# A change to a kernel

A Trainium2 kernel in raw Bass. Each change is traced through the code before it is run; then its result is given, and at the end why.

## The inputs

From the reference program:

~~~python
kernel_name = 'mk_xattn_seq_d2_seqx_r2_5af85a'
~~~

The reference program's inputs, by name, type and shape:

~~~text
x: float32 [16, 256, 512]
ctx_1024: float32 [16, 256, 512]
L0_xattn_ln1_g: float32 [512]
L0_xattn_ln1_b: float32 [512]
L0_xattn_ln2_g: float32 [512]
L0_xattn_ln2_b: float32 [512]
L0_xattn_ln3_g: float32 [512]
L0_xattn_ln3_b: float32 [512]
L0_xattn_a1_wq: float32 [512, 512]
L0_xattn_a1_wk: float32 [512, 512]
L0_xattn_a1_wv: float32 [512, 512]
L0_xattn_a1_wo: float32 [512, 512]
L0_xattn_a1_bo: float32 [512]
L0_xattn_a2_wq: float32 [512, 512]
L0_xattn_a2_wk: float32 [512, 512]
L0_xattn_a2_wv: float32 [512, 512]
L0_xattn_a2_wo: float32 [512, 512]
L0_xattn_a2_bo: float32 [512]
L0_xattn_ff_w1: float32 [512, 4096]
L0_xattn_ff_b1: float32 [4096]
L0_xattn_ff_w2: float32 [2048, 512]
L0_xattn_ff_b2: float32 [512]
L0_xattn_d_q1: float32 [1]
L0_xattn_d_k1: float32 [1]
L0_xattn_d_v1: float32 [1]
L0_xattn_d_w1: float32 [1]
L0_xattn_d_q2: float32 [1]
L0_xattn_d_k2: float32 [1]
L0_xattn_d_v2: float32 [1]
L0_xattn_d_w2: float32 [1]
L1_xattn_ln1_w: float32 [512]
L1_xattn_ln1_b: float32 [512]
L1_xattn_ln2_w: float32 [512]
L1_xattn_ln2_b: float32 [512]
L1_xattn_Wq: float32 [512, 512]
L1_xattn_bq: float32 [512]
L1_xattn_Wk: float32 [512, 512]
L1_xattn_bk: float32 [512]
L1_xattn_Wv: float32 [512, 512]
L1_xattn_bv: float32 [512]
~~~

## The kernel

This version passes the check below. Parts that the changes do not touch are left out, as marked.

~~~python
from contextlib import ExitStack
import concourse.bass as bass
from concourse import mybir
P = 128
ALU = mybir.AluOpType
ACT = mybir.ActivationFunctionType
F32 = mybir.dt.float32
BF16 = mybir.dt.bfloat16
F32R = mybir.dt.float32r
AX_X = mybir.AxisListType.X
B, TOK, D = 16, 256, 512
TT = TOK // P
KC = D // P
H0, DH0 = 16, 32
H1, DH1 = 8, 64
FF = 2048
FC = FF // P
GROUPS = H0 // 2
EPS = 1e-5
SCALE0 = DH0 ** -0.5
SCALE1 = DH1 ** -0.5
ROUND = 12582912.0
QMIN, QMAX, WMAX = -128.0, 127.0, 255.0
NAMES = ["x", "ctx_1024"] + ["L0_xattn_" + n for n in (
# ... lines 25 to 28 left out
def build(nc, t, out):
    ctx = ExitStack()
    def sb(stack, name, shape, dt=F32):
        return stack.enter_context(nc.sbuf_tensor(name, shape, dt))
    def ps(stack, name, shape, dt=F32):
        return stack.enter_context(nc.psum_tensor(name, shape, dt))
    def sem(name):
        return ctx.enter_context(nc.semaphore(name))
    with ctx:
# ... lines 38 to 40 left out
        mid = nc.dram_tensor("mid_dram", (B, P, TT, D), F32).ap()
# ... lines 42 to 70 left out
        def load_consts(sp):
            def load(dst, src):
                sp.dma_start(dst, src).then_inc(consts_loaded, 16)
                n_consts[0] += 16
            for n, dst in cols.items():
                load(dst[:], t[n])
            load(ff_b1[:], t["ff_b1"])
            for n, dst in rows.items():
                load(dst[:], t[n].partition_broadcast(P))
            for i, n in enumerate(("d_q1", "d_k1", "d_v1", "d_w1", "d_q2", "d_k2", "d_v2", "d_w2")):
                load(deltas[:, i:i + 1], t[n].partition_broadcast(P))
        N_CONSTS = 16 * (len(cols) + 1 + 4 + 8)
        def w_view(w):
            return w.rearrange("(k p) n -> p k n", p=P)
        def ln_sems(tag):
            return {k: sem(f"{tag}_{k}") for k in ("bn_stats_done", "moments_done", "vare_done", "rstd_done",
                                                   "xhat_done")}
        def ln_stats(dve, s, src, n):
            for j in range(TT):
                nc.vector.bn_stats(bn[:, j, :], src[:, j, :]).then_inc(s["bn_stats_done"], 1)
            dve.wait_ge(s["bn_stats_done"], TT * (n + 1))
            nc.vector.memset(spacer[:], 0.0)
            for j in range(TT):
                nc.vector.bn_aggr(mv[:, j, :], bn[:, j, :]).then_inc(s["moments_done"], 1)
        def ln_rstd(pool, s, n):
            pool.wait_ge(s["moments_done"], TT * (n + 1))
            nc.gpsimd.tensor_tensor(vare[:], mv[:, :, 1], eps[:], ALU.add).then_inc(s["vare_done"], 1)
            pool.wait_ge(s["vare_done"], n + 1)
            nc.gpsimd.tensor_tensor(rstd[:], vare[:], neghalf[:], ALU.pow).then_inc(s["rstd_done"], 1)
        def ln_xhat(dve, s, src, dst, n):
            dve.wait_ge(s["rstd_done"], n + 1)
            for j in range(TT):
                nc.vector.tensor_scalar(dst[:, j, :], src[:, j, :], mv[:, j, 0:1], rstd[:, j:j + 1],
                                        ALU.subtract, ALU.mult).then_inc(s["xhat_done"], 1)
        def transpose_chunks(bank, src, j):
            for c in range(2):
                for tt in range(TT):
                    k = 2 * j + c
                    last = nc.tensor.transpose(bank[:, c * TOK + tt * P:c * TOK + (tt + 1) * P],
                                               src[:, tt, k * P:(k + 1) * P], ident[:])
            return last
        def by_channel(bank, w, xT, j):
            for c in range(2):
                m = 2 * j + c
                for k in range(KC):
                    last = nc.tensor.matmul(bank[:, c * TOK:(c + 1) * TOK], w[:, k, m * P:(m + 1) * P], xT[:, k, :],
                                            start=(k == 0), stop=(k == KC - 1))
            return last
        def by_token(bank, w, xT, j):
            for k in range(KC):
                last = nc.tensor.matmul(bank[:], xT[:, k, j * P:(j + 1) * P], w[:, k, :],
                                        start=(k == 0), stop=(k == KC - 1))
            return last
        def split_matmul(acc, lhs, rhs, start, stop):
            for i, (l, r) in enumerate(((0, 0), (0, 1), (1, 0))):
                last = nc.tensor.matmul(acc, lhs(l), rhs(r), start=(start and i == 0), stop=(stop and i == 2))
            return last
        def by_channel_split(bank, w, xT, j):
            for c in range(2):
                m = 2 * j + c
                for k in range(KC):
                    last = split_matmul(bank[:, c * TOK:(c + 1) * TOK], lambda l: w[:, l, k, m * P:(m + 1) * P],
                                        lambda r: xT[:, r, k, :], k == 0, k == KC - 1)
            return last
        def by_token_split(bank, w, xT, j):
            for k in range(KC):
                last = split_matmul(bank[:], lambda l: xT[:, l, k, j * P:(j + 1) * P], lambda r: w[:, r, k, :],
                                    k == 0, k == KC - 1)
            return last
        def affine_act(dst, bank, j, g, b, done):
            for c in range(2):
                k = 2 * j + c
                last = nc.scalar.activation(dst[:, k, :], bank[:, c * TOK:(c + 1) * TOK], ACT.Identity,
                                            bias=b[:, k:k + 1], scale=g[:, k:k + 1])
            last.then_inc(done, 1)
        def affine_dve(dst, bank, j, g, b, done):
            for c in range(2):
                k = 2 * j + c
                last = nc.vector.tensor_scalar(dst[:, k, :], bank[:, c * TOK:(c + 1) * TOK], g[:, k:k + 1],
                                               b[:, k:k + 1], ALU.mult, ALU.add)
            last.then_inc(done, 1)
        PHASE2_FILLS = {0: [("q1", 0)], 1: [("q1", 1)], 2: [("k1", 0)], 3: [("k1", 1)], 4: [("o1", 0)],
                        5: [("o1", 1)], 6: [("v1", 0)], 7: [("ctxT", 0), ("ctxT", 1), ("v1", 1)]}
        PHASE1_FILLS = {0: [("h2T", 0), ("h2T", 1), ("k2", 0)], 1: [("q2", 0)], 2: [("q2", 1)], 3: [("k2", 1)],
                        4: [("o2", 0)], 5: [("o2", 1)], 6: [("v2", 0)], 7: [("hT", 0), ("hT", 1), ("v2", 1)]}
        def without(fills, *names):
            return {g: [f for f in fs if f[0] not in names] for g, fs in fills.items()}
        def listed(*phases):
            return [f for fills in phases for g in range(GROUPS) for f in fills.get(g, [])]
        def both(*names):
            return [(n, j) for n in names for j in range(2)]
        FIRST_FILLS = without(PHASE1_FILLS, "o2")
        ORDER = {
            "first": both("hT@0", "q1@0", "k1@0", "v1@0", "ctxT", "o1", "hT@1", "q1@1", "k1@1", "v1@1")
            + listed(FIRST_FILLS),
            "loop": listed(PHASE2_FILLS, PHASE1_FILLS),
            "peeled": listed(PHASE2_FILLS, without(PHASE1_FILLS, "hT")),
            "last": listed({4: [("o1", 0)], 5: [("o1", 1)], 7: both("ctxT")}) + both("o2")
            + listed(without(PHASE1_FILLS, "hT", "o2")) + both("o2@15"),
        }
        ROUNDS = B - 3
        def bank_of(stage, name, j):
            return 1 - j if name == "q2" else j
        def fills_of(stage, bank):
            return [f for f in ORDER[stage] if bank_of(stage, *f) == bank]
        def before(stage, b, name, j):
            bank = bank_of(stage, name, j)
            n = fills_of(stage, bank).index((name, j))
            if stage != "first":
                n += len(fills_of("first", bank))
                n += len(fills_of("loop", bank)) * (b if stage == "loop" else ROUNDS)
            if stage == "last":
                n += len(fills_of("peeled", bank))
            return n
        QUANTISED = ("q1", "k1", "v1", "q2", "k2", "v2")
        def kind_of(name):
            return name.split("@")[0]
        def quantised_before(stage, b, name, j):
            def those(s):
                return [f for f in ORDER[s] if kind_of(f[0]) in QUANTISED]
            n = those(stage).index((name, j))
            if stage != "first":
                n += len(those("first")) + len(those("loop")) * (b if stage == "loop" else ROUNDS)
            if stage == "last":
                n += len(those("peeled"))
            return n
        class Phase:
            def __init__(self, a, n, stage, b, fills, q_at, v_at, o_fill=None):
                self.a, self.n, self.stage, self.b, self.fills = a, n, stage, b, fills
                self.q_at, self.v_at, self.o_fill = q_at, v_at, o_fill
            def group(self, g):
                return GROUPS * self.n + g
            def steps(self, g):
                return self.fills.get(g, [])
        def at(stage, b, name, j):
            return (stage, b, name, j)
        def phase2(stage, b, n, fills, o_stage=None):
            if stage == "loop":
                base = 18 + 12 * b
            elif stage == "peeled":
                base = 18 + 12 * ROUNDS
            else:
                base = 18 + 12 * (ROUNDS + 1) + (6 if b == B - 1 else 0)
            return Phase(1, n, stage, b, fills, (base - 4, base - 2), base,
                         (stage, b, "o2" if isinstance(b, int) and b == B - 1 else "o1", 1))
        def phase1(stage, b, n, fills):
            base = 18 + 12 * (b if stage == "loop" else ROUNDS)
            return Phase(0, n, stage, b, fills, (base + 3, base + 4), base + 6, (stage, b, "o2", 1))
        TURNED = ("hT", "h2T", "ctxT")
        def turned_before(stage, b, name, j, kinds=TURNED):
            def those(s, fills=None):
                return [f[0] for f in (ORDER[s] if fills is None else fills)
                        if f[1] == 0 and kind_of(f[0]) in TURNED]
            n = 0
            if stage != "first":
                n += len(those("first")) + len(those("loop")) * (b if stage == "loop" else ROUNDS)
            if stage == "last":
                n += len(those("peeled"))
            here = those(stage, ORDER[stage][:ORDER[stage].index((name, j))])
            while here and kind_of(here[-1]) not in kinds:
                here.pop()
            return n + len(here)
        WEIGHTS = ("a1_wq", "a1_wk", "a1_wv", "a2_wk", "a2_wq", "a2_wv")
        W_CHUNKS = len(WEIGHTS) * KC
        STAGES = 2 * TT
        FIRST_CHUNKS = 3 * KC
        P_A = Phase(0, 0, "first", 0, {7: both("ctxT")}, (3, 4), 6)
        P_B = Phase(0, 1, "first", -1, FIRST_FILLS, (9, 10), 12, ("first", 0, "o1", 1))
        P_Y = phase2("last", B - 2, 30, {4: [("o1", 0)], 5: [("o1", 1)], 7: both("ctxT")})
        P_Z = phase2("last", B - 1, 31, {})
        def round_phases(stage, b):
            two_ = phase2(stage, b, 2 * b + 2, PHASE2_FILLS)
            fills = PHASE1_FILLS if stage == "loop" else without(PHASE1_FILLS, "hT")
            one_ = phase1(stage, b, 2 * b + 3, fills)
            if stage == "loop":
                prev = Phase(0, 2 * b + 1, "loop", b - 1, PHASE1_FILLS, None, 18 + 12 * b - 6, one_.o_fill)
            else:
                prev = phase1("loop", b - 1, 2 * b + 1, PHASE1_FILLS)
            return prev, two_, one_
        with ExitStack() as one:
            rows.update({n: sb(one, "r_" + n, [P, D]) for n in ("a1_bo", "a2_bo")})
            w1 = {n: sb(one, "w_" + n, [P, 2, KC, D], F32R) for n in WEIGHTS}
            wo = [sb(one, f"w_a{i + 1}_wo", [P, KC, D]) for i in range(2)]
            x_in = sb(one, "x_in", [P, TT, D])
            ctx_in = sb(one, "ctx_in", [P, TT, D])
            x_bo = sb(one, "x_bo", [P, TT, D])
            x1 = sb(one, "x1", [P, TT, D])
            x2 = sb(one, "x2", [P, TT, D])
            xhat = sb(one, "xhat", [P, TT, D])
            turned = sb(one, "turned", [P, KC, TOK])
            hT = sb(one, "hT", [P, 2, KC, TOK], F32R)
            ctxT = sb(one, "ctxT", [P, 2, KC, TOK], F32R)
            oT = sb(one, "oT", [P, KC, TOK])
            qT = [sb(one, f"qT{i}", [P, KC, TOK], BF16) for i in range(2)]
            kT = [sb(one, f"kT{i}", [P, KC, TOK], BF16) for i in range(2)]
            vQ = [sb(one, f"vQ{i}", [P, TT, D], BF16) for i in range(2)]
            shifted = sb(one, "shifted", [P, 2, D])
            e = sb(one, "e", [P, 2, 4, TOK])
            pq = sb(one, "pq", [P, 2, 4, TOK], BF16)
            pT = sb(one, "pT", [P, 2, 2, TT, TOK], BF16)
            negmax = sb(one, "negmax", [P, 2, 4])
            bias = sb(one, "bias", [P, 2, 4])
            sums = sb(one, "sums", [P, 2, 4])
            dsum = sb(one, "dsum", [P, 2, 4])
            rsum = sb(one, "rsum", [P, 2, 4])
            round_col = sb(one, "round_col", [P, 1])
            qk_scale4 = sb(one, "qk_scale4", [P, 2, 4])
            delta_w4 = sb(one, "delta_w4", [P, 2, 4])
            S = [ps(one, f"S{i}", [P, 2, 2, TOK]) for i in range(2)]
            T = ps(one, "T", [P, 2, TT, TOK], BF16)
            O = ps(one, "O", [P, 2, TOK])
            PJ = [ps(one, f"PJ{i}", [P, 512]) for i in range(2)]
            ln = ln_sems("ln")
            w_staged = [sem(f"w_staged{i}") for i in range(STAGES)]
            w_high_done = sem("w_high_done")
            w_low_done = sem("w_low_done")
            turned_high_done = sem("turned_high_done")
            turned_low_done = sem("turned_low_done")
            wo_loaded = [sem(f"wo_loaded{i}") for i in range(2)]
            x_loaded = sem("x_loaded")
            ctx_loaded = sem("ctx_loaded")
            x_bo_done = sem("x_bo_done")
            x1_bo_done = sem("x1_bo_done")
            x2_stored = sem("x2_stored")
            pj_filled = [sem(f"pj_filled{i}") for i in range(2)]
            pj_emptied = [sem(f"pj_emptied{i}") for i in range(2)]
            clipped = sem("clipped")
            quantised = sem("quantised")
            scores_done = sem("scores_done")
            max_done = sem("max_done")
            bias_done = sem("bias_done")
            exp_done = sem("exp_done")
            dsum_done = sem("dsum_done")
            rsum_done = sem("rsum_done")
            prob_scaled = sem("prob_scaled")
            prob_quantised = sem("prob_quantised")
            prob_transposed = sem("prob_transposed")
            pT_done = sem("pT_done")
            pv_done = sem("pv_done")
            oT_done = sem("oT_done")
            def stage_of(c):
                i = c % STAGES
                return (x1 if i < TT else x2)[:, i % TT, :]
            def act_weight_high(act, c):
                act.wait_ge(w_staged[c % STAGES], 16 * (c // STAGES + 1))
                nc.scalar.copy(w1[WEIGHTS[c // KC]][:, 0, c % KC, :], stage_of(c)).then_inc(w_high_done, 1)
            def dve_weight_low(dve, c):
                dve.wait_ge(w_high_done, c + 1)
                w = w1[WEIGHTS[c // KC]]
                nc.vector.tensor_tensor(w[:, 1, c % KC, :], stage_of(c), w[:, 0, c % KC, :],
                                        ALU.subtract).then_inc(w_low_done, 1)
            def chunks_beside(g):
                n = -(-(W_CHUNKS - FIRST_CHUNKS) // GROUPS)
                return range(FIRST_CHUNKS + n * g, min(FIRST_CHUNKS + n * (g + 1), W_CHUNKS))
            def wait_filled(eng, where):
                eng.wait_ge(pj_filled[bank_of(where[0], *where[2:])], before(*where) + 1)
            def wait_emptied(eng, where):
                eng.wait_ge(pj_emptied[bank_of(where[0], *where[2:])], before(*where) + 1)
            def ln_x1(b):
                return 2 * b + 2 if not (isinstance(b, int) and b == B - 1) else 2 * b + 1
            def ln_x(b):
                return 2 * b - 1
            def wait_weight(pe, name):
                pe.wait_ge(w_low_done, KC * (WEIGHTS.index(name) + 1))
            def pe_fill(pe, where):
# ... lines 336 to 339 left out
                if not (isinstance(n, int) and n == 0):
                    pe.wait_ge(pj_emptied[bank], n)
                if kind == "hT" or kind == "h2T":
                    seq = {"hT@0": 0, "hT@1": 1, "hT": b + 3, "h2T": b + 1}[name]
                    m = 0 if name == "hT@0" else (1 if name == "hT@1" else (ln_x(seq) if kind == "hT" else ln_x1(seq)))
                    pe.wait_ge(ln["xhat_done"], TT * (m + 1))
                    ins = transpose_chunks(PJ[bank], xhat, j)
                elif kind == "ctxT":
                    seq = 0 if stage == "first" else b + 1
                    pe.wait_ge(ctx_loaded, 16 * (seq + 1))
                    ins = transpose_chunks(PJ[bank], ctx_in, j)
                elif kind in ("o1", "o2"):
                    if stage == "first":
                        done = 1
                    elif name == "o2@15":
                        done = 32
                    elif stage == "last":
                        done = 30 if kind == "o1" else 31
                    else:
                        done = 2 * b + (2 if kind == "o1" else 3)
                    pe.wait_ge(oT_done, 2 * done)
                    if stage == "first":
                        pe.wait_ge(wo_loaded[0], 16)
                    ins = by_token(PJ[bank], wo[0 if kind == "o1" else 1], oT, j)
                else:
                    from_ctx = kind in ("k2", "v2")
                    pe.wait_ge(turned_low_done, 2 * turned_before(*where, ("ctxT",) if from_ctx else ("hT", "h2T")))
                    w = "a" + kind[1] + "_w" + kind[0]
                    if stage == "first":
                        wait_weight(pe, w)
                    ins = (by_token_split if kind[0] == "v" else by_channel_split)(
                        PJ[bank], w1[w], ctxT if from_ctx else hT, j)
                ins.then_inc(pj_filled[bank], 1)
            def pe_scores(pe, ph, g):
# ... lines 374 to 409 left out
            def pe_phase(pe, ph, prev, nxt):
                for g in range(GROUPS):
                    if g + 1 < GROUPS:
                        pe_scores(pe, ph, g + 1)
                    elif nxt:
                        pe_scores(pe, nxt, 0)
                    fills = ph.steps(g)
                    for name, j in fills:
                        if kind_of(name) in ("hT", "h2T", "ctxT"):
                            pe_fill(pe, at(ph.stage, ph.b, name, j))
                    if g >= 2:
# ... lines 421 to 427 left out
                    for name, j in fills:
                        if kind_of(name) not in ("hT", "h2T", "ctxT"):
                            pe_fill(pe, at(ph.stage, ph.b, name, j))
            def pe_drain(pe, ph):
                for g in range(3):
                    if g < 2:
                        pe_transpose_probs(pe, ph, g + GROUPS - 2)
                    pe_pv(pe, ph, g + GROUPS - 3)
            def act_shift(act, where):
                stage, b, name, j = where
                bank = bank_of(stage, name, j)
                wait_filled(act, where)
                n = quantised_before(*where)
                if not (isinstance(n, int) and n < 2):
                    act.wait_ge(quantised, n - 1)
                d = DELTA[kind_of(name)]
                nc.scalar.activation(shifted[:, bank, :], PJ[bank][:], ACT.Identity, bias=round_col[:, 0:1],
                                     scale=inv[:, d:d + 1]).then_inc(pj_emptied[bank], 1)
            def parts_of(where):
                return ctxT if kind_of(where[2]) == "ctxT" else hT
            def act_transposed(act, where):
                stage, b, name, j = where
                n = turned_before(*where)
                wait_filled(act, where)
                if not (isinstance(n, int) and n == 0):
                    act.wait_ge(turned_low_done, 2 * n)
                if kind_of(name) == "ctxT":
                    nc.scalar.copy(turned[:, 0:2, :], PJ[0][:].rearrange("p (c n) -> p c n", c=2)).then_inc(
                        pj_emptied[0], 1)
# ... lines 457 to 461 left out
            def act_exp(act, ph, g):
                n = ph.group(g)
                s = g % 2
                act.wait_ge(bias_done, n + 1)
                if not (isinstance(n, int) and n < 2):
                    act.wait_ge(prob_quantised, n - 1)
                for i in range(4):
                    nc.scalar.activation(e[:, s, i, :], S[s][:, i // 2, i % 2, :], ACT.Exp, bias=bias[:, s, i:i + 1],
                                         scale=qk_scale[:, ph.a:ph.a + 1],
                                         accum_out=sums[:, s, i:i + 1]).then_inc(exp_done, 1)
            def act_pT(act, ph, g):
                n = ph.group(g)
                act.wait_ge(prob_transposed, n + 1)
                if not (isinstance(n, int) and n < 2):
                    act.wait_ge(pv_done, n - 1)
                nc.scalar.copy(pT[:, g % 2], T[:]).then_inc(pT_done, 1)
            def act_oT(act, ph, half):
                act.wait_ge(pv_done, ph.group((half + 1) * GROUPS // 2))
                if half == 0 and ph.o_fill:
                    wait_filled(act, ph.o_fill)
                nc.scalar.activation(oT[:, 2 * half:2 * half + 2, :], O[:], ACT.Copy,
                                     scale=wv_scale[:, ph.a:ph.a + 1]).then_inc(oT_done, 1)
            def late(ph, prev, g):
                p, s = (ph, g - 1) if g else (prev, GROUPS - 1)
                if p is None:
                    return []
                return [at(p.stage, p.b, n, j) for n, j in p.steps(s) if kind_of(n) not in ("hT", "h2T", "ctxT")]
            def transposed(ph, g, j):
                return [at(ph.stage, ph.b, n, i) for n, i in ph.steps(g)
                        if kind_of(n) in ("hT", "h2T", "ctxT") and i == j]
            def act_phase(act, ph, prev):
                for g in range(GROUPS):
                    if ph is P_A:
                        for c in chunks_beside(g):
                            act_weight_high(act, c)
# ... lines 497 to 510 left out
            def act_drain(act, ph):
                for where in late(None, ph, 0):
                    act_shift(act, where)
                for g in range(2):
                    act_pT(act, ph, g + GROUPS - 2)
                act_oT(act, ph, 1)
# ... lines 517 to 526 left out
                nc.vector.tensor_scalar(dst, shifted[:, bank, :], ROUND, None, ALU.subtract).then_inc(quantised, 1)
            def dve_transposed(dve, where):
                stage, b, name, j = where
                n = turned_before(stage, b, name, 0)
                wait_filled(dve, where)
                if kind_of(name) == "ctxT":
                    nc.vector.tensor_copy(turned[:, 2:4, :], PJ[1][:].rearrange("p (c n) -> p c n", c=2)).then_inc(
                        pj_emptied[1], 1)
                else:
                    i = "2" if kind_of(name) == "h2T" else "1"
                    affine_dve(turned, PJ[1], 1, cols[f"ln{i}_g"], cols[f"ln{i}_b"], pj_emptied[1])
                wait_emptied(dve, where)
                parts = parts_of(where)
                nc.vector.tensor_copy(parts[:, 0, 2:4, :], turned[:, 2:4, :]).then_inc(turned_high_done, 1)
                dve.wait_ge(turned_high_done, 2 * (n + 1))
                nc.vector.tensor_tensor(parts[:, 1, 2:4, :], turned[:, 2:4, :], parts[:, 0, 2:4, :],
                                        ALU.subtract).then_inc(turned_low_done, 1)
            def dve_max(dve, ph, g):
                dve.wait_ge(scores_done, ph.group(g) + 1)
                nc.vector.tensor_reduce(negmax[:, g % 2, :], S[g % 2][:].rearrange("p i q n -> p (i q) n"), AX_X,
                                        ALU.max, negate=True).then_inc(max_done, 1)
            def dve_probs(dve, ph, g):
                n = ph.group(g)
                s = g % 2
                dve.wait_ge(dsum_done, n + 1)
                nc.vector.reciprocal(rsum[:, s, :], dsum[:, s, :]).then_inc(rsum_done, 1)
                dve.wait_ge(rsum_done, n + 1)
                for i in range(4):
                    nc.vector.tensor_scalar(e[:, s, i, :], e[:, s, i, :], rsum[:, s, i:i + 1], WMAX, ALU.mult,
                                            ALU.min).then_inc(prob_scaled, 1)
                dve.wait_ge(prob_scaled, 4 * (n + 1))
                if not (isinstance(n, int) and n < 2):
                    dve.wait_ge(prob_transposed, n - 1)
                nc.vector.tensor_scalar(pq[:, s], e[:, s], ROUND, ROUND, ALU.add,
                                        ALU.subtract).then_inc(prob_quantised, 1)
            def dve_residual(dve, where):
                stage, b, name, j = where
                seq = {"first": 0, "last": B - 1 if name in ("o1", "o2@15") else B - 2}.get(
                    stage, b + 1 if name == "o1" else b)
                wait_filled(dve, where)
                if name == "o1":
                    if j == 0:
                        dve.wait_ge(x_bo_done, seq + 1)
                        if stage != "first":
                            dve.wait_ge(x1_bo_done, seq)
                    src, dst = x_bo, x1
                else:
                    if j == 0:
                        dve.wait_ge(x1_bo_done, seq + 1)
                    src, dst = x2, x2
                nc.vector.tensor_tensor(dst[:, j, :], PJ[j][:], src[:, j, :], ALU.add).then_inc(pj_emptied[j], 1)
            def dve_ln_x1(dve, stage, b, m):
                for j in range(TT):
                    wait_emptied(dve, (stage, b, "o1", j))
                ln_stats(dve, ln, x1, m)
            def dve_phase(dve, ph, prev, nxt):
                for g in range(GROUPS):
                    if ph is P_A:
                        for c in chunks_beside(g):
                            dve_weight_low(dve, c)
                    if g + 1 < GROUPS:
                        dve_max(dve, ph, g + 1)
                    elif nxt:
                        dve_max(dve, nxt, 0)
                    for where in transposed(ph, g, 1):
                        dve_transposed(dve, where)
                    if g:
                        dve_probs(dve, ph, g - 1)
                    elif prev:
                        dve_probs(dve, prev, GROUPS - 1)
                    for where in late(ph, prev, g):
                        (dve_quantise if kind_of(where[2]) in QUANTISED else dve_residual)(dve, where)
                    if ("o1", 1) in ph.steps(5):
                        if g == 6:
                            dve_ln_x1(dve, ph.stage, ph.b, ln_x1(ph.b + 1))
                        if g == 7:
                            ln_xhat(dve, ln, x1, xhat, ln_x1(ph.b + 1))
                    if ("hT", 1) in ph.steps(7):
                        if g == 3:
                            dve.wait_ge(x_loaded, 16 * (ph.b + 4))
                            ln_stats(dve, ln, x_in, ln_x(ph.b + 3))
                        if g == 5:
                            ln_xhat(dve, ln, x_in, xhat, ln_x(ph.b + 3))
            def dve_drain(dve, ph):
                dve_probs(dve, ph, GROUPS - 1)
                for where in late(None, ph, 0):
                    dve_quantise(dve, where)
            def pool_bias(pool, ph, g):
                pool.wait_ge(max_done, ph.group(g) + 1)
                nc.gpsimd.tensor_tensor(bias[:, g % 2, :], negmax[:, g % 2, :], qk_scale4[:, ph.a, :],
                                        ALU.mult).then_inc(bias_done, 1)
            def pool_dsum(pool, ph, g):
                pool.wait_ge(exp_done, 4 * (ph.group(g) + 1))
                nc.gpsimd.tensor_tensor(dsum[:, g % 2, :], sums[:, g % 2, :], delta_w4[:, ph.a, :],
                                        ALU.mult).then_inc(dsum_done, 1)
            def pool_x_bo(pool, b):
                pool.wait_ge(x_loaded, 16 * (b + 1))
                for j in range(TT):
                    ins = nc.gpsimd.tensor_tensor(x_bo[:, j, :], x_in[:, j, :], rows["a1_bo"][:], ALU.add)
                ins.then_inc(x_bo_done, 1)
            def pool_x1_bo(pool, b):
                pool.wait_ge(x2_stored, 16 * b + 1)
                for j in range(TT):
                    ins = nc.gpsimd.tensor_tensor(x2[:, j, :], x1[:, j, :], rows["a2_bo"][:], ALU.add)
                ins.then_inc(x1_bo_done, 1)
            def pool_turned_low(pool, where):
                n = turned_before(*where)
                pool.wait_ge(turned_high_done, 2 * (n + 1))
                parts = parts_of(where)
                nc.gpsimd.tensor_tensor(parts[:, 1, 0:2, :], turned[:, 0:2, :], parts[:, 0, 0:2, :],
                                        ALU.subtract).then_inc(turned_low_done, 1)
            def pool_phase(pool, ph, nxt):
                for g in range(GROUPS):
                    if g + 1 < GROUPS:
                        pool_bias(pool, ph, g + 1)
                    elif nxt:
                        pool_bias(pool, nxt, 0)
                    for where in transposed(ph, g, 0):
                        pool_turned_low(pool, where)
                    if ph.a == 1 and g == 2 and ("o1", 1) in ph.steps(5):
                        pool_x1_bo(pool, ph.b)
                    pool_dsum(pool, ph, g)
                    if g == 6 and ("o1", 1) in ph.steps(5):
                        ln_rstd(pool, ln, ln_x1(ph.b + 1))
                        if ph.stage != "last":
                            for j in range(TT):
                                wait_emptied(pool, (ph.stage, ph.b, "o1", j))
                            pool_x_bo(pool, ph.b + 2)
                    if g == 3 and ("hT", 1) in ph.steps(7):
                        ln_rstd(pool, ln, ln_x(ph.b + 3))
            DELTA = {"q1": 0, "k1": 1, "v1": 2, "q2": 4, "k2": 5, "v2": 6}
            DEST = {"q1": qT[0], "k1": kT[0], "v1": vQ[0], "q2": qT[1], "k2": kT[1], "v2": vQ[1]}
            HEAVY0 = [("first", 0, n, j) for n in ("q1@0", "k1@0", "v1@0") for j in range(2)]
            HEAVY1 = [("first", 0, n, j) for n in ("q1@1", "k1@1", "v1@1") for j in range(2)]
            TAIL = [("last", B - 2, n, j) for g in range(GROUPS)
                    for n, j in without(PHASE1_FILLS, "hT", "o2").get(g, [])]
            with nc.Block() as block:
                @block.sync
                def _(sp):
                    sp.dma_start(x_in[:], x_v[0]).then_inc(x_loaded, 16)
                    load_consts(sp)
                    sp.dma_start(ctx_in[:], ctx_v[0]).then_inc(ctx_loaded, 16)
                    for c in range(W_CHUNKS):
                        if c >= STAGES:
                            sp.wait_ge(w_low_done, c - STAGES + 1)
                        k = c % KC
                        sp.dma_start(stage_of(c), t[WEIGHTS[c // KC]][k * P:(k + 1) * P, :]).then_inc(
                            w_staged[c % STAGES], 16)
                        if c == FIRST_CHUNKS:
                            sp.dma_start(wo[0][:], w_view(t["a1_wo"])).then_inc(wo_loaded[0], 16)
                    sp.dma_start(wo[1][:], w_view(t["a2_wo"])).then_inc(wo_loaded[1], 16)
                    sp.wait_ge(ln["xhat_done"], TT)
                    sp.wait_ge(x_bo_done, 1)
                    sp.dma_start(x_in[:], x_v[1]).then_inc(x_loaded, 16)
                    wait_filled(sp, ("first", 0, "ctxT", 1))
                    sp.dma_start(ctx_in[:], ctx_v[1]).then_inc(ctx_loaded, 16)
                    sp.wait_ge(ln["xhat_done"], 2 * TT)
                    sp.wait_ge(x_bo_done, 2)
                    sp.dma_start(x_in[:], x_v[2]).then_inc(x_loaded, 16)
                    def store(stage, b, name="o2"):
                        for j in range(TT):
                            wait_emptied(sp, (stage, b, name, j))
                        sp.dma_start(mid[B - 1 if name == "o2@15" else b], x2[:]).then_inc(x2_stored, 16)
                    with sp.Fori(0, ROUNDS) as b:
                        sp.wait_ge(x_bo_done, b + 3)
                        sp.dma_start(x_in[:], x_v[b + 3]).then_inc(x_loaded, 16)
                        wait_filled(sp, ("loop", b, "ctxT", 1))
                        sp.dma_start(ctx_in[:], ctx_v[b + 2]).then_inc(ctx_loaded, 16)
                        store("loop", b)
                    wait_filled(sp, ("peeled", ROUNDS, "ctxT", 1))
                    sp.dma_start(ctx_in[:], ctx_v[B - 1]).then_inc(ctx_loaded, 16)
                    store("peeled", ROUNDS)
                    store("last", B - 2)
                    store("last", B - 1, "o2@15")
                    sp.wait_ge(x2_stored, 16 * B + 1)
                @block.gpsimd
                def _(pool):
                    nc.gpsimd.memset(ident[:], 0.0).then_inc(ident_zeroed, 1)
                    pool.wait_ge(ident_zeroed, 1)
                    nc.gpsimd.affine_select(out=ident[:], in_=ident[:], compare_op=ALU.not_equal, fill=1.0, base=0,
                                            pattern=[[-1, P]], channel_multiplier=1).then_inc(ident_ready, 1)
                    nc.gpsimd.memset(neghalf[:], -0.5).then_inc(consts_set, 1)
                    nc.gpsimd.memset(credit[:], 0.0).then_inc(x2_stored, 1)
                    nc.gpsimd.memset(eps[:], EPS).then_inc(consts_set, 1)
                    pool.wait_ge(consts_set, 2)
                    ln_rstd(pool, ln, 0)
                    pool_turned_low(pool, ("first", 0, "hT@0", 0))
                    pool.wait_ge(consts_loaded, N_CONSTS)
                    pool_x_bo(pool, 0)
                    pool.wait_ge(scales_ready, 10)
                    pool_bias(pool, P_A, 0)
                    pool_phase(pool, P_A, None)
                    ln_rstd(pool, ln, 1)
                    for j in range(TT):
                        wait_emptied(pool, ("first", 0, "o1", j))
                    pool_x_bo(pool, 1)
                    pool_turned_low(pool, ("first", 0, "hT@1", 0))
                    ln_rstd(pool, ln, 2)
                    prev, two_, one_ = round_phases("loop", 0)
                    pool_bias(pool, P_B, 0)
                    pool_phase(pool, P_B, two_)
                    with pool.Fori(0, ROUNDS) as b:
                        prev, two_, one_ = round_phases("loop", b)
                        pool_phase(pool, two_, one_)
                        pool_phase(pool, one_, phase2("loop", b + 1, 2 * b + 4, {}))
                    prev, two_, one_ = round_phases("peeled", ROUNDS)
                    pool_phase(pool, two_, one_)
                    pool_phase(pool, one_, P_Y)
                    pool_phase(pool, P_Y, None)
                    pool_turned_low(pool, ("last", B - 2, "h2T", 0))
                    pool_x1_bo(pool, B - 1)
# ... lines 738 to 740 left out
                def _(dve):
# ... lines 742 to 762 left out
                    for a in range(2):
                        nc.vector.tensor_copy(qk_scale4[:, a, :], qk_scale[:, a:a + 1].to_broadcast([P, 4]))\
                            .then_inc(scales_ready, 1)
                    dve_transposed(dve, ("first", 0, "hT@0", 1))
                    for c in range(FIRST_CHUNKS):
                        dve_weight_low(dve, c)
                    for where in HEAVY0:
                        dve_quantise(dve, where)
                    dve_max(dve, P_A, 0)
                    dve_phase(dve, P_A, None, None)
                    dve.wait_ge(x_loaded, 32)
                    ln_stats(dve, ln, x_in, 1)
                    dve_probs(dve, P_A, GROUPS - 1)
                    ln_xhat(dve, ln, x_in, xhat, 1)
                    for j in range(TT):
                        dve_residual(dve, ("first", 0, "o1", j))
                    dve_transposed(dve, ("first", 0, "hT@1", 1))
                    dve_ln_x1(dve, "first", 0, 2)
                    for where in HEAVY1:
                        dve_quantise(dve, where)
# ... lines 783 to 786 left out
                    with dve.Fori(0, ROUNDS) as b:
                        prev, two_, one_ = round_phases("loop", b)
                        dve_phase(dve, two_, prev, one_)
                        dve_phase(dve, one_, two_, phase2("loop", b + 1, 2 * b + 4, {}))
                    prev, two_, one_ = round_phases("peeled", ROUNDS)
                    dve_phase(dve, two_, prev, one_)
                    dve_phase(dve, one_, two_, P_Y)
                    dve_phase(dve, P_Y, one_, None)
                    dve_drain(dve, P_Y)
                    for j in range(TT):
                        dve_residual(dve, ("last", B - 2, "o2", j))
                    for where in TAIL:
                        if kind_of(where[2]) in QUANTISED:
# ... lines 800 to 805 left out
                    for j in range(TT):
                        dve_residual(dve, ("last", B - 2, "o2@15", j))
                @block.scalar
                def _(act):
                    act.wait_ge(consts_loaded, N_CONSTS)
                    act.wait_ge(scales_ready, 10)
                    act_transposed(act, ("first", 0, "hT@0", 0))
                    for c in range(FIRST_CHUNKS):
                        act_weight_high(act, c)
                    for where in HEAVY0:
                        act_shift(act, where)
                    act_phase(act, P_A, None)
                    act_drain(act, P_A)
                    act_transposed(act, ("first", 0, "hT@1", 0))
                    for where in HEAVY1:
                        act_shift(act, where)
# ... lines 822 to 828 left out
                    act_phase(act, one_, two_)
                    act_phase(act, P_Y, one_)
                    act_drain(act, P_Y)
                    for where in TAIL:
                        if kind_of(where[2]) in QUANTISED:
# ... lines 834 to 839 left out
                def _(pe):
                    pe.wait_ge(ident_ready, 1)
                    pe.wait_ge(ident16_ready, 1)
                    for j in range(2):
                        pe_fill(pe, ("first", 0, "hT@0", j))
                    for where in HEAVY0:
                        pe_fill(pe, where)
                    pe_scores(pe, P_A, 0)
                    pe_phase(pe, P_A, None, None)
                    pe_drain(pe, P_A)
                    for name in ("o1", "hT@1"):
                        for j in range(2):
                            pe_fill(pe, ("first", 0, name, j))
                    for where in HEAVY1:
                        pe_fill(pe, where)
# ... lines 855 to 858 left out
                    with pe.Fori(0, ROUNDS) as b:
                        prev, two_, one_ = round_phases("loop", b)
                        pe_phase(pe, two_, prev, one_)
                        pe_phase(pe, one_, two_, phase2("loop", b + 1, 2 * b + 4, {}))
                    prev, two_, one_ = round_phases("peeled", ROUNDS)
                    pe_phase(pe, two_, prev, one_)
                    pe_phase(pe, one_, two_, P_Y)
                    pe_phase(pe, P_Y, one_, None)
                    pe_drain(pe, P_Y)
                    for j in range(2):
                        pe_fill(pe, ("last", B - 2, "o2", j))
                    for where in TAIL:
                        pe_fill(pe, where)
# ... lines 872 to 874 left out
                    for j in range(2):
                        pe_fill(pe, ("last", B - 2, "o2@15", j))
        HC = FC // 2
        with ExitStack() as both_halves:
            w2 = {n: sb(both_halves, "w_" + n, [P, KC, D]) for n in ("Wq", "Wk", "Wv")}
            part = nc.dram_tensor("part_dram", (B, P, TT, D), F32).ap()
            late_w_loaded = sem("late_w_loaded")
            for half in range(2):
              attends = half == 1
              tag = "AB"[half]
              with ExitStack() as two:
# ... lines 886 to 914 left out
                AG = [ps(two, f"AG{i}{tag}", [P, 512]) for i in range(2)]
                Y = [ps(two, f"Y{i}{tag}", [P, 512]) for i in range(2)]
                XT = [ps(two, f"XT{i}{tag}", [P, 512]) for i in range(2)]
# ... lines 918 to 951 left out
                STATS_AT, TURN_AT = (4, None) if attends else (3, 6)
                BASE_UNIT = 16 if attends else 1
                FILLS = (0, 1, 2, 3) + (("k", "v", "q") if attends else ())
                def fill2(b, name):
                    return len(FILLS) * b + FILLS.index(name)
                LNS = ("cT", "h3T'", "h4T") if attends else ("h3T'",)
                def ln_no(b, name, last=False):
                    if name == "h3T":
                        return 0
                    return 1 + len(LNS) * b + LNS.index(name) - (1 if last and name == "h4T" else 0)
                def pe_turn(pe, b, name, j, last=False):
                    n = ln_no(b, name, last)
                    pe.wait_ge(xt_emptied[j], n)
                    pe.wait_ge(ln4["xhat_done"], TT * (n + 1))
                    transpose_chunks(XT[j], xhatB if name in ("h3T", "h3T'") else xhatA, j).then_inc(xt_filled[j], 1)
                def pe_project(pe, b, name, j, last=False):
                    pe.wait_ge(ag_emptied[j], fill2(b, name))
                    for i in range(2):
                        pe.wait_ge(xt_emptied[i], ln_no(b, "h4T" if name == "q" else "cT", last) + 1)
                    if name == "v":
                        ins = by_token(AG[j], w2["Wv"], cT, j)
                    else:
                        ins = by_channel(AG[j], w2["W" + name], h4T if name == "q" else cT, j)
                    ins.then_inc(ag_filled[j], 1)
# ... lines 976 to 985 left out
                def pe_down(pe, b, f):
                    pe.wait_ge(mid_low_done, HC * b + f + 1)
                    if f == 0:
                        pe.wait_ge(x3_done, TT * b)
                    for tt in range(TT):
                        ins = split_matmul(Y[tt][:], lambda l: mid_parts[:, f % 2, l, tt * P:(tt + 1) * P],
                                           lambda r: down[:, f, r, :], f == 0, f == HC - 1)
                    ins.then_inc(down_done, 1)
# ... lines 994 to 1025 left out
                def q_ready(b):
                    return fill2(b, "q") + 1
# ... lines 1028 to 1062 left out
                def affine_of(name):
                    base_name, dst = {"c": ("p_ln2", lambda: cT), "h3": ("ln3", lambda: h3T),
                                      "h4": ("p_ln1", lambda: h4T)}[name.split("T")[0]]
                    g = cols[base_name + ("_w" if base_name[0] == "p" else "_g")]
                    return dst(), g, cols[base_name + "_b"]
                def act_weights_high(act, f):
                    act.wait_ge(up_staged[f % 2], 32 * (f // 2 + 1))
                    nc.scalar.copy(up[:, f, 0].rearrange("p k g n -> p g k n"), stage_up[:, f % 2]).then_inc(
                        w_high_done, 1)
                    act.wait_ge(down_staged[f % 2], 16 * (f // 2 + 1))
                    nc.scalar.copy(down[:, f, 0, :], stage_down[:, f % 2, :]).then_inc(w_high_done, 1)
# ... lines 1074 to 1093 left out
                def act_h3_high(act, b):
                    if isinstance(b, int) and b == 0:
                        act.wait_ge(xt_emptied[0], 1)
                    else:
                        act.wait_ge(xt_emptied[0], ln_no(b - 1, "h3T'") + 1)
                        act.wait_ge(ag_filled[1], fill2(b - 1, 3) + 1)
                    nc.scalar.copy(h3_parts[:, 0, 0:2, :], h3T[:, 0:2, :]).then_inc(h3_high_done, 1)
                def act_gate(act, b, f):
                    act.wait_ge(ag_filled[f % 2], fill2(b, f // 2) + 1)
                    if f >= 2:
                        act.wait_ge(mid_done, HC * b + f - 1)
                    c = FC + half * HC + f
                    nc.scalar.activation(gate[:, f % 2, :], AG[f % 2][:, TOK:2 * TOK], ACT.Gelu,
                                         bias=ff_b1[:, c:c + 1]).then_inc(gate_done, 1)
                def act_exp4(act, b, h):
                    act.wait_ge(max4_done, H1 * b + h + 1)
                    for qt in range(TT):
                        nc.scalar.activation(e4[:, h % 2, qt, :], S4[:, qt, :], ACT.Exp,
                                             bias=negmax4[:, h % 2, qt:qt + 1],
                                             accum_out=sums4[:, qt, h:h + 1]).then_inc(exp4_done, 1)
                def act_p4T(act, b, h):
                    act.wait_ge(probs4_transposed, H1 * b + h + 1)
                    if h >= 2:
                        act.wait_ge(pv4_done, H1 * b + h - 1)
                    nc.scalar.copy(p4T[:, h % 2], T4).then_inc(p4T_done, 1)
# ... lines 1119 to 1141 left out
                def dve_weights_low(dve, f):
                    dve.wait_ge(w_high_done, 2 * (f + 1))
                    nc.vector.tensor_tensor(up[:, f, 1].rearrange("p k g n -> p g k n"), stage_up[:, f % 2],
                                            up[:, f, 0].rearrange("p k g n -> p g k n"), ALU.subtract).then_inc(
                        w_low_done, 1)
                    nc.vector.tensor_tensor(down[:, f, 1, :], stage_down[:, f % 2, :], down[:, f, 0, :],
                                            ALU.subtract).then_inc(w_low_done, 1)
# ... lines 1149 to 1192 left out
                def dve_max4(dve, b, h):
                    dve.wait_ge(scores4_done, H1 * b + h + 1)
                    nc.vector.tensor_reduce(negmax4[:, h % 2, :], S4, AX_X, ALU.max, negate=True).then_inc(
                        max4_done, 1)
# ... lines 1197 to 1212 left out
                def dve_x3(dve, b):
                    dve.wait_ge(down_done, HC * (b + 1))
                    dve.wait_ge(base_ready, BASE_UNIT * (b + 1))
                    if attends:
                        dve.wait_ge(x3_bv_done, b)
                    else:
                        dve.wait_ge(stored, 16 * b + 1)
                    for j in range(TT):
                        nc.vector.tensor_tensor(x3[:, j, :], Y[j][:], base[:, j, :], ALU.add).then_inc(x3_done, 1)
# ... lines 1222 to 1260 left out
                def pool_base(pool, b):
                    pool.wait_ge(y_loaded, 16 * (b + 1))
                    pool.wait_ge(x3_done, TT * b)
                    for j in range(TT):
                        ins = nc.gpsimd.tensor_tensor(base[:, j, :], y_in[:, j, :], rows["ff_b2"][:], ALU.add)
                    ins.then_inc(base_ready, 1)
                def pool_h3_low(pool, b):
                    pool.wait_ge(h3_high_done, 2 * (b + 1))
                    nc.gpsimd.tensor_tensor(h3_parts[:, 1, 0:2, :], h3T[:, 0:2, :], h3_parts[:, 0, 0:2, :],
                                            ALU.subtract).then_inc(h3_low_done, 1)
                def pool_mid_low(pool, b, f):
                    pool.wait_ge(mid_high_done, HC * b + f + 1)
                    nc.gpsimd.tensor_tensor(mid_parts[:, f % 2, 1, :], mid_act[:, f % 2, :],
                                            mid_parts[:, f % 2, 0, :], ALU.subtract).then_inc(mid_low_done, 1)
# ... lines 1275 to 1297 left out
                        def load_y(b):
                            sp.dma_start(y_in[:], mid[b]).then_inc(y_loaded, 16)
                        def load_base(b):
                            sp.dma_start(base[:], part[b]).then_inc(base_ready, 16)
                        def load_kv(b):
                            sp.dma_start(kv_in[:], ctx_v[b]).then_inc(kv_loaded, 16)
                        def h3_normed(b):
                            return TT * (ln_no(b, "h3T'") + 1)
# ... lines 1306 to 1316 left out
                        def store(b, done):
                            if attends:
                                sp.wait_ge(res_done, done)
                                sp.dma_start(out_v[b], res).then_inc(stored, 16)
                            else:
                                sp.wait_ge(x3_done, done)
                                sp.dma_start(part[b], x3[:]).then_inc(stored, 16)
# ... lines 1324 to 1359 left out
                    def _(pool):
                        nc.gpsimd.memset(credit[:], 0.0).then_inc(stored, 1)
                        ln_rstd(pool, ln4, 0)
                        pool_h3_low(pool, 0)
                        pool_sequence2(pool, 0)
                        with pool.Fori(1, B - 1) as b:
                            pool_sequence2(pool, b)
                        pool_sequence2(pool, B - 1, last=True)
# ... lines 1368 to 1430 left out
def kernel(**inputs):
# ... lines 1432 to 1437 left out
    for name, a in layout(inputs).items():
        arrays[f"in_{name}_dram"] = a
        t[name] = nc.dram_tensor(f"in_{name}_dram", a.shape, _mybir.dt.from_np(a.dtype), kind="ExternalInput").ap()
    out = nc.dram_tensor("out_dram", (B, TOK, D), F32, kind="ExternalOutput").ap()
# ... lines 1442 to 1445 left out
~~~

## The check

Each version is built for the chip and then run in the instruction-level simulator with its race detector on. The run must end, and the outputs must be finite and agree with the reference within bounds. A version can fail by a data race, a semaphore race, a deadlock, NaN or inf, wrong values, a read of memory that it has not written, or a refusal by the build. The simulator fills memory that was never written with NaN and refuses most reads of bytes that still belong to an earlier tile.

## Change 1, to the kernel above

~~~diff
--- before.py
+++ after.py
@@ -149,10 +149,12 @@
                 last = nc.vector.tensor_scalar(dst[:, k, :], bank[:, c * TOK:(c + 1) * TOK], g[:, k:k + 1],
                                                b[:, k:k + 1], ALU.mult, ALU.add)
             last.then_inc(done, 1)
-        PHASE2_FILLS = {0: [("q1", 0)], 1: [("q1", 1)], 2: [("k1", 0)], 3: [("k1", 1)], 4: [("o1", 0)],
-                        5: [("o1", 1)], 6: [("v1", 0)], 7: [("ctxT", 0), ("ctxT", 1), ("v1", 1)]}
+        PHASE2_FILLS = {0: [("q1", 0)], 1: [("q1", 1)], 2: [("k1", 0)], 3: [("k1", 1)],
+                         4: [("ctxT", 0), ("ctxT", 1), ("o1", 0)], 5: [("o1", 1)], 6: [("v1", 0)], 7: [("v1", 1)]}
         PHASE1_FILLS = {0: [("h2T", 0), ("h2T", 1), ("k2", 0)], 1: [("q2", 0)], 2: [("q2", 1)], 3: [("k2", 1)],
-                        4: [("o2", 0)], 5: [("o2", 1)], 6: [("v2", 0)], 7: [("hT", 0), ("hT", 1), ("v2", 1)]}
+                         4: [("o2", 0)], 5: [("o2", 1)], 6: [("v2", 0)], 7: [("hT", 0), ("hT", 1), ("v2", 1)]}
+        CTX_AT, HT_AT = 4, 7
+        STATS_X_AT, XHAT_X_AT = 3, 5
         def without(fills, *names):
             return {g: [f for f in fs if f[0] not in names] for g, fs in fills.items()}
         def listed(*phases):
@@ -165,7 +167,7 @@
             + listed(FIRST_FILLS),
             "loop": listed(PHASE2_FILLS, PHASE1_FILLS),
             "peeled": listed(PHASE2_FILLS, without(PHASE1_FILLS, "hT")),
-            "last": listed({4: [("o1", 0)], 5: [("o1", 1)], 7: both("ctxT")}) + both("o2")
+            "last": listed(without(PHASE2_FILLS, "q1", "k1", "v1")) + both("o2")
             + listed(without(PHASE1_FILLS, "hT", "o2")) + both("o2@15"),
         }
         ROUNDS = B - 3
@@ -234,9 +236,9 @@
         W_CHUNKS = len(WEIGHTS) * KC
         STAGES = 2 * TT
         FIRST_CHUNKS = 3 * KC
-        P_A = Phase(0, 0, "first", 0, {7: both("ctxT")}, (3, 4), 6)
+        P_A = Phase(0, 0, "first", 0, {CTX_AT: both("ctxT")}, (3, 4), 6)
         P_B = Phase(0, 1, "first", -1, FIRST_FILLS, (9, 10), 12, ("first", 0, "o1", 1))
-        P_Y = phase2("last", B - 2, 30, {4: [("o1", 0)], 5: [("o1", 1)], 7: both("ctxT")})
+        P_Y = phase2("last", B - 2, 30, without(PHASE2_FILLS, "q1", "k1", "v1"))
         P_Z = phase2("last", B - 1, 31, {})
         def round_phases(stage, b):
             two_ = phase2(stage, b, 2 * b + 2, PHASE2_FILLS)
@@ -601,11 +603,11 @@
                             dve_ln_x1(dve, ph.stage, ph.b, ln_x1(ph.b + 1))
                         if g == 7:
                             ln_xhat(dve, ln, x1, xhat, ln_x1(ph.b + 1))
-                    if ("hT", 1) in ph.steps(7):
-                        if g == 3:
+                    if ("hT", 1) in ph.steps(HT_AT):
+                        if g == STATS_X_AT:
                             dve.wait_ge(x_loaded, 16 * (ph.b + 4))
                             ln_stats(dve, ln, x_in, ln_x(ph.b + 3))
-                        if g == 5:
+                        if g == XHAT_X_AT:
                             ln_xhat(dve, ln, x_in, xhat, ln_x(ph.b + 3))
             def dve_drain(dve, ph):
                 dve_probs(dve, ph, GROUPS - 1)
@@ -652,7 +654,7 @@
                             for j in range(TT):
                                 wait_emptied(pool, (ph.stage, ph.b, "o1", j))
                             pool_x_bo(pool, ph.b + 2)
-                    if g == 3 and ("hT", 1) in ph.steps(7):
+                    if g == STATS_X_AT and ("hT", 1) in ph.steps(HT_AT):
                         ln_rstd(pool, ln, ln_x(ph.b + 3))
             DELTA = {"q1": 0, "k1": 1, "v1": 2, "q2": 4, "k2": 5, "v2": 6}
             DEST = {"q1": qT[0], "k1": kT[0], "v1": vQ[0], "q2": qT[1], "k2": kT[1], "v2": vQ[1]}
~~~

### Trace

1. Hunks, in order.
 - `PHASE2_FILLS`: `ctxT` halves move from step 7 to the head of step 4, before `("o1", 0)`. This touches PJ[0], PJ[1], `pj_filled`, `pj_emptied`, `turned`, `ctxT`, `turned_high_done` and `turned_low_done`.
 - `PHASE1_FILLS`: indentation only.
 - New constants: `CTX_AT, HT_AT = 4, 7` and `STATS_X_AT, XHAT_X_AT = 3, 5`.
 - `ORDER["last"]`: its head becomes `listed(without(PHASE2_FILLS, "q1", "k1", "v1"))`.
 - `P_A`: `ctxT` goes to step 4. `P_Y` takes the same filtered dictionary.
 - `dve_phase` and `pool_phase`: the literals 7, 3 and 5 become the constants, with the same values.

2. Does `ORDER` still match the issue order on PE? `listed` gives the loop order q1 0, q1 1, k1 0, k1 1, ctxT 0, ctxT 1, o1 0, o1 1, v1 0, v1 1. `pe_phase` issues turned kinds first in a step, then the others: at g=4 ctxT 0, ctxT 1, then o1 0. That matches. For "last", the filter gives empty lists except 4: ctxT 0, ctxT 1, o1 0 and 5: o1 1, and `P_Y` holds the same dictionary. "first" keeps `ctxT` after `v1@0` and before `o1`. `P_A` issues it after HEAVY0 and before `o1`, so this agrees too.

3. Bank counts by hand. Loop, phase 2, bank 0: q1, k1, ctxT, o1, v1 at indices 0 to 4. Bank 1 has the same order. In bank 0 only ctxT, o1 and v1 change index (old o1 2, v1 3, ctxT 4), and every waiter computes through `before`. At index 3, o1 0 waits for `pj_emptied[0]` to cover ctxT 0. `act_transposed` gives that increment on its PJ[0] copy. At index 3 of bank 1, o1 1 waits for the DVE copy of ctxT 1. The total per round is unchanged, so phase 1 indices stay. Each new fill waits for every earlier drain of its bank, so increments by ACT and by DVE on one `pj_emptied` are serialised by PE.

4. Is old `ctxT` still being read when the new one lands? Its readers on PE are k2 and v2, the last being v2 1 at g=7 of phase 1. The writers are ACT, after `wait_filled` on ctxT 0; DVE, after `wait_filled` on ctxT 1; and Pool, after `turned_high_done` reaches 2*(n+1). The transposes follow v2 1 on PE, and the Trainium skill (TensorE) says matmuls start and complete in program order. The `pj_filled` increment therefore covers those reads. This holds for b=0 (readers in `P_B`), b=6, peeled b=13, and `P_Y`.

5. Do the consumers wait for the right turn? `turned_before` on loop v1 0 has here = [ctxT], which is popped because the kind is not hT. The result is n, which ends with the hT of the previous step 7 (or of "first" for b=0). q1 and k1 have here = [], the same n. k2 has [ctxT, h2T]; h2T is popped, giving n+1, so `turned_low_done` is at 2(n+1) and both ctxT halves are complete. q2 gets n+2. In "last", k2 again gets n+1. The sequence of turned operations is still hT, ctxT, h2T.

6. Is `turned` free at g=4? `act_transposed` waits for `turned_low_done` at 2n, so Pool has finished reading channels 0:2. DVE alone uses channels 2:4, and since its prior read it has waited in `dve_probs` for `rsum_done`, raised by its own later reciprocal. Could DVE's next low increment stand in for a missing Pool one? DVE's low waits for `turned_high_done` at 2(n+1), which needs ACT's high copy, and ACT waits at 2n before that turn. No substitution is possible.

7. Deadlock at g=4 of phase 2. PE issues scores 5, then ctxT 0, which needs k1 0 drained (ACT late at g=3), then ctxT 1, which needs k1 1 drained (ACT late at g=4). DVE runs max 5, then waits for ctxT 1 before `dve_probs(3)` and before quantising k1 1. Does ACT's shift of k1 1 need something from DVE after that point? It waits for `quantised` at n-1, where n is its own index. That covers items up to q1 1, quantised at DVE g=2. No cycle arises there. `act_phase` is partly left out, so its order within a step is not visible. The old step 7 had the same relation, v1 0 being late there and needing its drain before ctxT 0 could fill. The old h2T step also needed v1 1 drained from bank 1 in the same step.

8. Pool at g=4: `pool_bias(5)` comes first, then `pool_turned_low`, then `pool_dsum(4)`. DVE's `dve_probs(3)` needs dsum 3, issued at Pool g=3. ACT's exp 4 needs bias 4 (Pool g=3) and `prob_quantised` through group 2 (DVE g=3). All lie earlier than the new block.

9. Interaction with oT. o1 0 needs `oT_done` of the previous phase's half 1. By the indices in `pe_drain`, PV of previous group 7 falls at g=2. `act_oT` half 1 can thus run at ACT g=2 or 3, though its line is left out. Half 0 waits for `pv_done` of four groups, reached at g=6, and for o1 1 filled at g=5, still earlier. ctxT itself never waits on oT. A late placement of half 1 after ACT's transposed step at g=4 could block PE in PV 0 at g=3, but no printed line shows that.

10. `ctx_in` lifetime. PE in loop b waits for `ctx_loaded` at 16*(b+2): 32 at b=0, 224 at b=12, 240 at peeled b=13 and 256 at `P_Y`. SP loads indices 0 and 1, then b+2 for 13 rounds (2 to 14), then 15, making 16 loads. Each overwrite follows `wait_filled` on ctxT 1, which covers both halves' reads by in-order PE. In the loop SP first waits for `x_bo_done` at b+3, given at Pool g=6. The fill wait has then normally passed, and the load is due only by the next phase 2, g=4. The peeled load precedes `store`, so `P_Y` is not held by a cycle.

11. `P_A` at g=4 also carries weight chunks 20 and 21. SP stages them after `w_low_done` reaches 17 and 18, given by DVE at g=2. ACT's high copies start the step, and DVE's low copies start its own. The ctxT block comes after these chunks on DVE, and chunks 22 and 23 at g=5 need nothing from it in reverse. `ctx_in` for sequence 0 is queued before any weight. `HEAVY0` drains both banks first.

12. Layer norm. `dve_ln_x1` at g=6 waits on o1 emptied through `wait_emptied`, with recomputed counts. `ln_xhat` at g=7 writes `xhat`, which ctxT does not read. The x statistics steps keep their values. `("o1", 1) in ph.steps(5)` still holds for `P_Y`, and q, k, v counts in `quantised_before` are unchanged.

13. Weighing. No printed line yields a fault. The riskiest new access is the overwrite of `ctxT` three groups earlier, closed by `wait_filled` together with in-order PE completion. The remaining doubt is the unseen order inside `act_phase`. The forecast is that the version passes.

Verdict before the run: it passes the check (chance of passing: 90 in 100).

### Result

The version passed the check.

## Why change 1 passed

A near version deadlocked:

~~~text
DeadlockException: Deadlock detected!
simulate(): machine quiescent with 8 timeline(s) still parked — deadlock:
  Core 0: PE waits for ACT, ACT waits for PE.
  The program has branches, so an instruction said to be still to come may never run.
  Core 0: PE is stuck at I-10221 (FusedRegOps, just before kernel.py:109): pj_emptied0 (Sem129) is 17 and must be >= 18. ACT I-2409 (Activation, kernel.py:446) adds 1 on each pass of its loop, and ACT is stuck in that loop at I-10207; 28 more instructions would add to it.
[cut]
~~~

From that version to this one:

~~~diff
--- before.py
+++ after.py
@@ -151,8 +151,8 @@
             last.then_inc(done, 1)
         PHASE2_FILLS = {0: [("q1", 0)], 1: [("q1", 1)], 2: [("k1", 0)], 3: [("k1", 1)],
-                         4: [("o1", 0)], 5: [("ctxT", 0), ("ctxT", 1), ("o1", 1)], 6: [("v1", 0)], 7: [("v1", 1)]}
+                         4: [("ctxT", 0), ("ctxT", 1), ("o1", 0)], 5: [("o1", 1)], 6: [("v1", 0)], 7: [("v1", 1)]}
         PHASE1_FILLS = {0: [("h2T", 0), ("h2T", 1), ("k2", 0)], 1: [("q2", 0)], 2: [("q2", 1)], 3: [("k2", 1)],
                          4: [("o2", 0)], 5: [("o2", 1)], 6: [("v2", 0)], 7: [("hT", 0), ("hT", 1), ("v2", 1)]}
-        CTX_AT, HT_AT = 5, 7
+        CTX_AT, HT_AT = 4, 7
         STATS_X_AT, XHAT_X_AT = 3, 5
         def without(fills, *names):
~~~

The danger is PE's bank 0 wait before `ctxT` 0. Bank 0 gets 15 fills in "first". In loop trip 0, q1 0 and k1 0 make 17. Here `ctxT` 0 comes next, so `pe.wait_ge(pj_emptied[bank], n)` asks for 17. The 17th is ACT's `act_shift` of k1 0, late at g=3, which does not depend on the new turn.

The near version put `("o1", 0)` ahead of `ctxT` 0, so PE needed 18. The 18th is DVE's increment in `dve_residual`, late at g=5. In `dve_phase` that call stands after `dve_transposed`, whose `wait_filled` needs `ctxT` 1, which PE issues after `ctxT` 0. PE and DVE then wait on each other, matching "is 17 and must be >= 18". The message names ACT as an adder and as stuck. By the count the missing increment is DVE's, so ACT is likely a victim waiting for `ctxT` 0; the message is cut before any DVE line.

In bank 1 `ctxT` 1 asks for 17 as well, and k1 1 is drained by ACT at g=4. That shift needs only q1 1 quantised, done by DVE at g=2. In the passing kernel before the change, the DVE drain of o1 0, late at g=5, stood on its queue before `dve_transposed` at g=7, and that protected `ctxT` 0. The rule comes from the code: a drain must not stand on its queue behind a wait for the fill that needs it.

The trace in hindsight. The forecast was right. Step 7 decided it: it followed `ctxT` 0 to k1 0, `ctxT` 1 to k1 1, and the shift of k1 1 to q1 1, quantised at g=2. Step 7 did not say why an ACT drain matters where a DVE drain would close a cycle, which is what the near run exposes. Steps 7 and 9 left doubts on left-out parts: the order inside `act_phase` and the place of `act_oT` half 1. The pass settles that neither blocks this version in the simulator; a chip was not run.

To carry over. When a fill is moved in a schedule over shared PSUM banks, find which engine drains the preceding fill of that bank, and check that this drain is not queued behind a wait for the moved fill.
